# Decoder layer: attention, decayed recurrence and feed-forward with spline-interpolated weights

A Trainium2 kernel in Tile, and a series of changes to it. Each change is traced through the code, then its result is given.

The attention loop walks 32 steps, four groups of 512 tokens with two sequences and four head quads each: TensorE makes scores, transposes and weighted sums, VectorE and ScalarE take the maxima, exponentials and evictions, and GpSimd combines the feed-forward weight taps. Background work runs as generators: `units` (projections, output products, feed-forward inputs) advance inside `fill`, and `chains` (recurrence scans, norms, outcomes) advance one step per `slot`. The feed-forward loop then treats each group with `gate_up`, `gather`, `exact`, `into_sums` and `finish`, and `outcome` adds the residual, normalises and stores. `Ordered` keeps each engine's instructions in program order, while Tile adds the semaphores and hands out the pool slots, of which `row` has six and `mm` four.

## The inputs

The reference program's inputs, by name, type and shape:

~~~text
x: float32 [8, 256, 512]
ctx_2048: float32 [8, 256, 512]
L0_attn_Wq: float32 [512, 512]
L0_attn_Wk: float32 [512, 512]
L0_attn_Wv: float32 [512, 512]
L0_attn_Wo: float32 [512, 512]
L0_attn_Wdown: float32 [32, 32]
L0_attn_Wup: float32 [32, 32]
L0_xattn_decay: float32 [1, 16, 1]
L0_ffn_gate_cp: float32 [8134]
L0_ffn_up_cp: float32 [8134]
L0_ffn_down_cp: float32 [8134]
~~~

## The kernel

This version passes the check below.

~~~python
from contextlib import ExitStack
import numpy as np
import concourse.bass as bass
import concourse.tile as tile
from concourse import mybir
from concourse.masks import make_identity
from concourse._compat import with_exitstack
F32 = mybir.dt.float32
U32 = mybir.dt.uint32
AF = mybir.ActivationFunctionType
ALU = mybir.AluOpType
AX = mybir.AxisListType
PSUM = bass.MemoryType.PSUM
P = 128
B, T, D = 8, 256, 512
NH, DH = 16, 32
NT = B * T
DC = D // P
INTER = 2048
NCTRL = INTER * D * 10 // 1289
EPS = 1e-5
GT = 512
NG = NT // GT
TC = GT // P
ND = 4
NTILE = INTER // P
NSUM = 8
NSEG = 4
ROT = 244
WIN = 11
STEP, SPAN = 8, 129
RAW = 4 * WIN
K2 = 64
CH = 64
BASE = (
    (0, 0, 0, 0),
    (1, 1, 2, 1),
    (3, 3, 4, 4),
    (5, 5, 6, 6),
    (7, 7, 8, 8),
    (9, 9, 10, 9),
    (12, 11, 12, 11),
    (13, 13, 13, 13),
)
ALONE = (1070, 1135, 1477, 2003, 2025, 2047)
F32_MAX = float(np.finfo(np.float32).max)
def ffn_plan():
    n = INTER * D
    t = np.linspace(0.0, NCTRL - 1.0, n, dtype=np.float64)
    step = (NCTRL - 1.0) / (n - 1.0)
    period = (n - 1.0) / (NCTRL - 1.0)
    piece = np.clip(np.floor(t).astype(np.int64), 0, NCTRL - 2)
    first = (-(float(INTER) * np.arange(D))) % period
    first[first == 0] = period
    order = np.roll(np.argsort(first, kind="stable"), -ROT)
    outs, bounds = [], []
    exact = np.full(INTER, -1)
    for d in range(ND):
        rows = order[d * P : (d + 1) * P]
        lead = first[rows[0]]
        at = first[rows] + np.where(first[rows] < lead - 1e-9, period, 0.0)
        wins = []
        for j in range(-1, 18):
            b = np.clip(np.ceil(at + period * j - 1e-9).astype(int), 0, INTER)
            if b.max() > 0 and b.min() < INTER:
                wins.append((b.min(), b.max()))
                exact[b.min() : b.max()] = d
        outs.append(rows)
        bounds.append(wins)
    copies, perm = [], []
    for d in range(ND):
        todo = sorted(int(h) for h in outs[d])
        runs = []
        for r in range(26):
            m = [h for h in todo if h % 26 == r]
            while m:
                c = 1
                while c < len(m) and m[c] == m[0] + 26 * c:
                    c += 1
                runs.append((m[0], c))
                m = m[c:]
        runs.sort(key=lambda x: (x[1], x[0] // 26, x[0]))
        while runs:
            h0, c = runs.pop(0)
            best = []
            for nxt in [x for x in runs if x[1] == c]:
                dr, chain = nxt[0] - h0, [nxt]
                while (h0 + dr * (len(chain) + 1), c) in runs:
                    chain.append((h0 + dr * (len(chain) + 1), c))
                if len(chain) > len(best):
                    best = chain
            for x in best:
                runs.remove(x)
            dr = best[0][0] - h0 if best else 0
            copies.append((len(perm), h0, len(best) + 1, dr, c))
            for a in range(len(best) + 1):
                perm += [h0 + dr * a + 26 * m for m in range(c)]
        outs[d] = np.array(perm[d * P :])
    kg = piece.reshape(INTER, D)
    knots = [np.flatnonzero(np.diff(kg[i])) + 1 for i in range(INTER)]
    lows = [min(max(STEP * t - 1, 0), SPAN - WIN) for t in range(NTILE)]
    lows = [[a + SPAN * s for s in range(4)] for a in lows]
    may = [[t for t in range(NTILE) if all(any(a <= b <= a + WIN for a in lows[t]) for b in k)] for k in knots]
    segs = []
    for wins in bounds:
        edges = [0] + [x for w in wins for x in w] + [INTER]
        segs.append([(edges[2 * s], edges[2 * s + 1]) for s in range(len(wins) + 1)])
    seg_of = [
        np.array([next(s for s, (a, b) in enumerate(segs[d] + [(0, INTER)]) if a <= i < b) for i in range(INTER)])
        for d in range(ND)
    ]
    def covers(u, d):
        return range(BASE[u][d], BASE[u][d] + NSEG - (u == 0))
    def sums_for(i, d):
        if i in ALONE:
            return [0]
        return [u for u in range(NSUM) if all(e == d or seg_of[e][i] in covers(u, e) for e in range(ND))]
    room = P // ND // NSUM
    held = {(t, d, u): [] for t in range(NTILE) for d in range(ND) for u in range(NSUM)}
    choices = [
        [(t, d, u) for t in may[i] for d in ((exact[i],) if exact[i] >= 0 else range(ND)) for u in sums_for(i, d)]
        for i in range(INTER)
    ]
    def place(i, seen):
        for k in choices[i]:
            if k in seen:
                continue
            seen.add(k)
            if len(held[k]) < room:
                held[k].append(i)
                return True
            for other in list(held[k]):
                if any(k2 not in seen for k2 in choices[other]):
                    held[k].remove(other)
                    if place(other, seen):
                        held[k].append(i)
                        return True
                    held[k].append(other)
        return False
    for i in sorted(range(INTER), key=lambda i: len(choices[i])):
        assert place(i, set())
    def nodes(a, b):
        x = np.arange(a, b, dtype=np.float64)
        if b - a <= 4:
            at = np.concatenate([x, np.full(4 - len(x), float(a))])
            return at, np.eye(max(len(x), 1), 4)[: len(x)]
        at = (a + b - 1) / 2.0 - (b - 1 - a) / 2.0 * np.cos(np.pi * (np.arange(4) + 0.5) / 4)
        f = np.ones((len(x), 4))
        for k in range(4):
            for m in range(4):
                if m != k:
                    f[:, k] *= (x - at[m]) / (at[k] - at[m])
        return at, f
    def taps(sample, k):
        f = sample * step - k
        b = np.stack(
            [
                -0.5 * f + f**2 - 0.5 * f**3,
                1.0 - 2.5 * f**2 + 1.5 * f**3,
                0.5 * f + 2.0 * f**2 - 1.5 * f**3,
                -0.5 * f**2 + 0.5 * f**3,
            ]
        )
        return b, np.stack([np.clip(k + a, 0, NCTRL - 1) for a in (-1, 0, 1, 2)])
    parts = [
        np.array([sorted(held[t, d, u])[m] for d in range(ND) for m in range(room) for u in range(NSUM)])
        for t in range(NTILE)
    ]
    up_b = np.zeros((4, P, INTER // 2))
    up_i = np.zeros((4, P, INTER // 2), np.int64)
    mom = np.zeros((P, DC, 2, 64))
    for t in range(NTILE):
        places = [(np.arange(WIN)[:, None] + np.array(lows[t], dtype=np.float64)).reshape(-1)]
        inside = []
        edges = [0] + [x for a in lows[t] for x in (a, min(a + WIN, D))] + [D]
        for s in range(5):
            a, b = edges[2 * s], edges[2 * s + 1]
            inside.append(min(a, D - 1))
            at = np.full(4, float(inside[-1]))
            if b > a:
                at, f = nodes(a, b)
                for c in (s - 1, s):
                    lo, hi = max(a, c * P), min(b, (c + 1) * P)
                    if 0 <= c < DC and lo < hi:
                        mom[lo - c * P : hi - c * P, c, s - c, t :: NTILE] = f[lo - a : hi - a]
                assert a >= (s - 1) * P and b <= (s + 1) * P
            places.append(at)
        places = np.concatenate(places)
        rows = parts[t][None, :]
        within = np.concatenate([np.minimum(places[:RAW], D - 1).astype(int), np.repeat(inside, 4)])[:, None]
        b, i = taps(rows * D + places[:, None], piece[rows * D + within])
        b = b * (places < D)[None, :, None]
        at = slice(t % 2 * K2, (t % 2 + 1) * K2), slice(t // 2 * P, (t // 2 + 1) * P)
        up_b[:, at[0], at[1]], up_i[:, at[0], at[1]] = b, i
    fact = [[nodes(a, b) if b > a else (np.full(4, float(min(a, INTER - 1))), None) for a, b in s] for s in segs]
    dn_b = np.zeros((4, P, (NTILE + ND) * P))
    dn_i = np.zeros((4, P, (NTILE + ND) * P), np.int64)
    sums = np.zeros((P, NTILE, K2))
    alone = {}
    for t in range(NTILE):
        rows = parts[t]
        for d in range(ND):
            q = slice(d * 32, (d + 1) * 32)
            sample = outs[d][None, :] * INTER + rows[q, None]
            dn_b[:, q, t * P : (t + 1) * P], dn_i[:, q, t * P : (t + 1) * P] = taps(sample, piece[sample])
        for p, i in enumerate(rows):
            u = p % NSUM
            r = t % NSUM + NSUM * (p // NSUM)
            for d in range(ND):
                if d == p // 32:
                    continue
                s = seg_of[d][i]
                if i in ALONE:
                    free = [s for s in range(NSEG) if s not in covers(0, d) or segs[d][s][0] == segs[d][s][1]]
                    taken = alone.setdefault(d, [])
                    taken.append(i)
                    x = free[(len(taken) - 1) // 4] * 4 + (len(taken) - 1) % 4
                    sums[r, t // NSUM * NSUM + u, x * ND + d] = 1.0
                else:
                    x = (s - BASE[u][d]) * 4 + np.arange(4)
                    sums[r, t // NSUM * NSUM + u, x * ND + d] = fact[d][s][1][i - segs[d][s][0]]
    for u in range(NSUM):
        for d in range(ND):
            col = slice((NTILE + d) * P, (NTILE + d + 1) * P)
            for s in range(NSEG):
                a, b = segs[d][BASE[u][d] + s]
                at, inner = fact[d][BASE[u][d] + s][0], np.full(4, min(a, INTER - 1))
                if u == 0 and (s not in covers(0, d) or a == b):
                    at, inner = np.zeros(4), np.zeros(4, np.int64)
                    for k in range(min(4, len(alone[d]))):
                        at[k] = inner[k] = alone[d].pop(0)
                r = ((u % 2 * 16 + s * 4 + np.arange(4)) * 4 + u // 2)[:, None]
                c = np.arange(col.start, col.stop)[None, :]
                inner = piece[outs[d][None, :] * INTER + inner[:, None]]
                dn_b[:, r, c], dn_i[:, r, c] = taps(outs[d][None, :] * INTER + at[:, None], inner)
    assert not any(alone.values())
    return lows, mom, up_b, up_i, dn_b, dn_i, sums, copies, perm
def chunked(*parts):
    return np.ascontiguousarray(np.stack([a.reshape(4, P, -1, CH).transpose(2, 1, 0, 3) for a in parts], 2))
def blocks(a):
    o = np.zeros((P, P), np.float32)
    for j in range(0, P, DH):
        o[j : j + DH, j : j + DH] = a
    return o
class Ordered:
    class Engine:
        def __init__(self, tc, engine):
            self.tc, self.engine = tc, engine
        def __getattr__(self, name):
            f = getattr(self.engine, name)
            return lambda *a, **k: self.tc.keep_in_program_order(f(*a, **k))
    def __init__(self, tc):
        for name in ("tensor", "vector", "scalar", "gpsimd", "sync"):
            setattr(self, name, self.Engine(tc, getattr(tc.nc, name)))
@with_exitstack
def decoder_kernel(ctx: ExitStack, tc: tile.TileContext, x, xT, ctxT, wq, wkT, wvT, woT, wdownT, wup, decay, up_taps, down_taps, mom_f, sum_f, out, plan):
    nc = tc.nc
    scale = 1.0 / float(np.sqrt(DH))
    lows, copies = plan
    const = ctx.enter_context(tc.tile_pool(name="const", bufs=1, side="left"))
    small = ctx.enter_context(tc.tile_pool(name="small", bufs=4, side="left"))
    rows = ctx.enter_context(tc.tile_pool(name="rows", bufs=6, side="left"))
    ps_big = ctx.enter_context(tc.tile_pool(name="ps_big", bufs=4, space=PSUM))
    ps_mm = ctx.enter_context(tc.tile_pool(name="ps_mm", bufs=4, space=PSUM))
    ident = const.tile([P, P], F32, name="ident")
    make_identity(nc, ident)
    neghalf = const.tile([P, 4], F32, name="neghalf")
    nc.gpsimd.memset(neghalf, -0.5)
    x2 = const.tile([P, NT // P, D], F32, name="x2")
    wg = const.tile([P, INTER // 2], F32, name="wg")
    wu = const.tile([P, INTER // 2], F32, name="wu")
    wd = const.tile([P, (NTILE + ND) * P], F32, name="wd")
    done = ExitStack()
    last = done.enter_context(tc.tile_pool(name="last", bufs=1, side="right"))
    mid = ExitStack()
    att = mid.enter_context(tc.tile_pool(name="att", bufs=1, side="right"))
    first = ExitStack()
    early = first.enter_context(tc.tile_pool(name="early", bufs=1, side="right"))
    nc = Ordered(tc)
    units, chains = [], []
    def slot():
        for c in list(chains):
            if next(c, c) is c:
                chains.remove(c)
    def fill(n):
        for i in range(n):
            if units:
                next(units[0][1])
                units[0][2] -= 1
                if not units[0][2]:
                    units.pop(0)
            if i % 2:
                slot()
                some_taps()
    def norm_plain(h, s, o):
        nm = small.tile([P, 1], F32, tag="nm", name="nm")
        nc.vector.tensor_scalar(nm, s, -1.0 / D, None, ALU.mult)
        yield
        ss = small.tile([P, 1], F32, tag="ss", name="ss")
        nc.scalar.activation(o, h, AF.Square, bias=nm, accum_out=ss)
        yield
        va = small.tile([P, 1], F32, tag="va", name="va")
        nc.gpsimd.tensor_scalar(va, ss, 1.0 / D, EPS, ALU.mult, ALU.add)
        rs = small.tile([P, 1], F32, tag="rs", name="rs")
        nc.gpsimd.tensor_tensor(rs, va, neghalf[:, 0:1], ALU.pow)
        yield
        nc.vector.tensor_scalar(o, h, nm, rs, ALU.add, ALU.mult)
    def norm_wide(h, s, o):
        nm = small.tile([P, 1], F32, tag="nm", name="nm")
        nc.vector.tensor_scalar(nm, s, -1.0 / D, None, ALU.mult)
        mx = small.tile([P, 1], F32, tag="mx", name="mx")
        nc.vector.tensor_reduce(mx, h, AX.X, ALU.max, apply_absolute_value=True)
        yield
        nc.vector.tensor_scalar(mx, mx, 1.0, None, ALU.max)
        c = small.tile([P, 1], F32, tag="c", name="c")
        nc.vector.reciprocal(c, mx)
        nmc = small.tile([P, 1], F32, tag="nmc", name="nmc")
        nc.vector.tensor_tensor(nmc, nm, c, ALU.mult)
        ce = small.tile([P, 1], F32, tag="ce", name="ce")
        nc.vector.tensor_scalar(ce, c, c, EPS, ALU.mult, ALU.mult)
        t = small.tile([P, 1], F32, tag="t", name="t")
        nc.vector.tensor_scalar(t, mx, 2.0**-70, None, ALU.mult)
        yield
        ss = small.tile([P, 1], F32, tag="ss", name="ss")
        nc.scalar.activation(o, h, AF.Square, bias=nmc, scale=c, accum_out=ss)
        yield
        va = small.tile([P, 1], F32, tag="va", name="va")
        nc.vector.tensor_scalar(va, ss, 1.0 / D, ce, ALU.mult, ALU.add)
        rs = small.tile([P, 1], F32, tag="rs", name="rs")
        nc.gpsimd.tensor_tensor(rs, va, neghalf[:, 0:1], ALU.pow)
        tt = small.tile([P, 1], F32, tag="tt", name="tt")
        nc.vector.tensor_scalar(tt, t, t, ss, ALU.mult, ALU.mult)
        ok = small.tile([P, 1], F32, tag="ok", name="ok")
        nc.vector.tensor_scalar(ok, tt, F32_MAX * 2.0**-140, c, ALU.is_le, ALU.mult)
        yield
        rc = small.tile([P, 1], F32, tag="rc", name="rc")
        nc.vector.tensor_tensor(rc, rs, ok, ALU.mult)
        nc.vector.tensor_scalar(o, h, nm, rc, ALU.add, ALU.mult)
    folded, qkvs, rs, sums, xs, yTs = {}, {}, {}, {}, {}, {}
    def taps():
        todo = [(up_taps, s, (wg, wu)) for s in range(INTER // 2 // CH)]
        todo += [(down_taps, s, (wd,)) for s in range(wd.shape[1] // CH)]
        loaded = []
        for at in range(len(todo) + 1):
            if at < len(todo):
                src, s, ws = todo[at]
                c = att.tile([P, 3, 4, CH], F32, tag="taps", name="taps", bufs=2)
                nc.sync.dma_start(out=c[:, : len(ws) + 1], in_=src[s])
                loaded.append(c)
            if at:
                _, s, ws = todo[at - 1]
                c = loaded.pop(0)
                for j, w in enumerate(ws):
                    c4 = c[:, j + 1]
                    nc.gpsimd.tensor_tensor(c4, c4, c[:, 0], ALU.mult)
                    nc.gpsimd.tensor_tensor(c4[:, 0:2, :], c4[:, 0:2, :], c4[:, 2:4, :], ALU.add)
                    nc.gpsimd.tensor_tensor(w[:, s * CH : (s + 1) * CH], c4[:, 0, :], c4[:, 1, :], ALU.add)
            yield
    def some_taps():
        made[0] += 0.62
        while made[0] >= 1:
            made[0] -= 1
            next(weights, None)
    weights, made = taps(), [0]
    def group_tiles(g):
        pool, tag = (att, "odd") if g % 2 else (early, "even")
        return [pool.tile([P, DC, GT], F32, tag=f"{n}_{tag}", name=f"{n}_g") for n in "qkv"]
    def load_x(g):
        xT_g = early.tile([P, DC, GT], F32, tag="xT", name="xT_g")
        nc.sync.dma_start(out=xT_g, in_=xT[:, g * GT : (g + 1) * GT].rearrange("(c p) t -> p c t", p=P))
        return xT_g
    def evict_qkv(g, name, m, ps):
        o = qkvs[g]["qkv".index(name)][:, m, :]
        if name == "q":
            nc.scalar.mul(o, ps, scale)
        elif name == "k":
            nc.vector.tensor_copy(o, ps)
        else:
            nc.scalar.copy(o, ps)
    def project(g, name, m, xT_g):
        ps = ps_mm.tile([P, GT], F32, tag="mm", name=f"ps_{name}")
        for c in range(DC):
            if name == "v":
                lhsT, rhs = xT_g[:, c, m * P : (m + 1) * P], folded[name][:, c, :]
            else:
                lhsT, rhs = folded[name][:, c, m * P : (m + 1) * P], xT_g[:, c, :]
            nc.tensor.matmul(ps, lhsT=lhsT, rhs=rhs, start=(c == 0), stop=(c == DC - 1))
            if c < DC - 1:
                yield
        evict_qkv(g, name, m, ps)
        yield
    def projections(g, xT_g):
        qkvs[g] = group_tiles(g)
        return [[name, project(g, name, m, xT_g), DC] for name in "qkv" for m in range(DC)]
    def recur(n):
        r = last.tile([P, DC, T], F32, tag="r", name="r", bufs=2)
        nc.sync.dma_start(out=r, in_=ctxT[:, n * T : (n + 1) * T].rearrange("(c p) t -> p c t", p=P))
        rs[n] = r
        yield
        yield
        nc.gpsimd.tensor_tensor(r, r, r, ALU.mult)
        yield
        yield
        for ch in range(DC):
            nc.vector.tensor_tensor_scan(
                r[:, ch, :], dec[:, ch : ch + 1].to_broadcast([P, T]), r[:, ch, :], 0.0, ALU.mult, ALU.add
            )
            yield
    def scores(s):
        g, bb, quad = steps[s]
        qT, kT, _ = qkvs[g]
        t0 = bb * T
        sc = [ps_big.tile([P, 2, T], F32, tag="big", name="sc") for _ in range(4)]
        for qc in range(2):
            for j in range(4):
                at = slice(j * DH, (j + 1) * DH)
                nc.tensor.matmul(
                    sc[j][:, qc, :],
                    lhsT=qT[at, quad, t0 + qc * P : t0 + (qc + 1) * P],
                    rhs=kT[at, quad, t0 : t0 + T],
                    start=True,
                    stop=True,
                )
        return sc
    def exponentials(s, j, sc):
        g, bb, quad = steps[s]
        n = g * 2 + bb
        if n not in sums:
            sums[n] = small.tile([P, 2, NH], F32, tag="sums", name="sums")
        h = quad * 4 + j
        nmax = small.tile([P, 2], F32, tag="nmax", name="nmax")
        nc.vector.tensor_reduce(nmax, sc, AX.X, ALU.max, negate=True)
        e = att.tile([P, 2, T], F32, tag="e", name="e", bufs=6)
        for qc in range(2):
            nc.scalar.activation(
                e[:, qc, :], sc[:, qc, :], AF.Exp, bias=nmax[:, qc : qc + 1], accum_out=sums[n][:, qc, h : h + 1]
            )
        return e
    def transposed(e):
        tr = ps_mm.tile([P, 2, T], F32, tag="mm", name="tr_e")
        for kc in range(2):
            for qc in range(2):
                nc.tensor.transpose(tr[:, kc, qc * P : (qc + 1) * P], e[:, qc, kc * P : (kc + 1) * P], ident)
        return tr
    def evicted(tr, copy):
        eT = att.tile([P, 2, T], F32, tag="eT", name="eT", bufs=4)
        copy(eT, tr)
        return eT
    def weighted(s, eTs, av):
        g, bb, quad = steps[s]
        v_g = qkvs[g][2]
        for kc in range(2):
            for j in range(4):
                h = quad * 4 + j
                nc.tensor.matmul(
                    av[j * DH : (j + 1) * DH, quad % 2, :],
                    lhsT=v_g[:, bb * 2 + kc, h * DH : (h + 1) * DH],
                    rhs=eTs[j][:, kc, :],
                    start=(kc == 0),
                    stop=(kc == 1),
                )
    def load_rows(n):
        xs[n] = []
        for qc in range(2):
            x_t = rows.tile([P, D], F32, tag="row", name="x_t")
            r0 = (n * 2 + qc) * P
            nc.sync.dma_start(out=x_t, in_=x[r0 : r0 + P, :])
            xs[n].append(x_t)
    def output(n, qc):
        ps = ps_mm.tile([P, D], F32, tag="mm", name="ps_o")
        for c in range(DC):
            nc.tensor.matmul(
                ps,
                lhsT=yTs[n][c // 2][:, c % 2, qc * P : (qc + 1) * P],
                rhs=w_o[:, c, :],
                start=(c == 0),
                stop=(c == DC - 1),
            )
            if c < DC - 1:
                yield
        h1 = rows.tile([P, D], F32, tag="row", name="h1")
        s1 = small.tile([P, 1], F32, tag="s1", name="s1")
        nc.vector.scalar_tensor_tensor(h1, ps, 1.0, xs[n][qc], ALU.mult, ALU.add, accum_out=s1)
        chains.append(norms(n, qc, h1, s1))
        yield
    def norms(n, qc, h1, s1):
        x1 = rows.tile([P, D], F32, tag="row", name="x1")
        yield from norm_plain(h1, s1, x1)
        tr = ps_mm.tile([P, D], F32, tag="mm", name="tr_r")
        for c in range(DC):
            nc.tensor.transpose(tr[:, c * P : (c + 1) * P], rs[n][:, c, qc * P : (qc + 1) * P], ident)
        yield
        h2 = rows.tile([P, D], F32, tag="row", name="h2")
        s2 = small.tile([P, 1], F32, tag="s2", name="s2")
        nc.vector.scalar_tensor_tensor(h2, tr, 1.0, x1, ALU.add, ALU.mult, accum_out=s2)
        yield from norm_wide(h2, s2, x2[:, n * 2 + qc, :])
    bd_down = early.tile([P, P], F32, name="bd_down")
    bd_up = early.tile([P, P], F32, name="bd_up")
    dec = const.tile([P, DC], F32, name="dec")
    bd_qk = early.tile([P, P], F32, name="bd_qk")
    bd_vo = early.tile([P, P], F32, name="bd_vo")
    w_q = early.tile([P, DC, D], F32, name="w_q")
    w_k = early.tile([P, DC, D], F32, name="w_k")
    w_v = early.tile([P, DC, D], F32, name="w_v")
    w_o = last.tile([P, DC, D], F32, name="w_o")
    folded.update(q=w_q, k=w_k, v=w_v)
    xT_g = early.tile([P, DC, GT], F32, tag="xT", name="xT_g")
    for c in range(DC):
        nc.sync.dma_start(out=w_k[:, c, :], in_=wkT[c * P : (c + 1) * P, :])
        nc.scalar.dma_start(out=xT_g[:, c, :], in_=xT[c * P : (c + 1) * P, 0:GT])
    nc.scalar.dma_start(out=bd_down, in_=wdownT)
    nc.scalar.dma_start(out=bd_up, in_=wup)
    nc.scalar.dma_start(out=dec, in_=decay)
    raw_q = att.tile([P, DC, D], F32, tag="q_odd", name="raw_q")
    nc.sync.dma_start(out=raw_q, in_=wq.rearrange("(c p) i -> p c i", p=P))
    nc.sync.dma_start(out=w_v, in_=wvT.rearrange("(c p) i -> p c i", p=P))
    raw_o = att.tile([P, DC, D], F32, tag="k_odd", name="raw_o")
    nc.sync.dma_start(out=raw_o, in_=woT.rearrange("(c p) i -> p c i", p=P))
    NQ = NH // 4
    steps = [(g, bb, quad) for g in range(NG) for bb in range(GT // T) for quad in range(NQ)]
    qkvs[0] = group_tiles(0)
    ks = [ps_big.tile([P, GT], F32, tag="big", name="ps_k0") for _ in range(DC)]
    for c in range(DC):
        for m in range(DC):
            nc.tensor.matmul(
                ks[m], lhsT=w_k[:, c, m * P : (m + 1) * P], rhs=xT_g[:, c, :], start=(c == 0), stop=(c == DC - 1)
            )
    ps = ps_mm.tile([P, 2, P], F32, tag="mm", name="ps_bd")
    nc.tensor.matmul(ps[:, 0, :], lhsT=bd_down, rhs=bd_down, start=True, stop=True)
    nc.tensor.matmul(ps[:, 1, :], lhsT=bd_up, rhs=bd_down, start=True, stop=True)
    nc.vector.tensor_copy(bd_qk, ps[:, 0, :])
    nc.scalar.copy(bd_vo, ps[:, 1, :])
    for m in range(DC):
        evict_qkv(0, "k", m, ks[m])
    for m in range(DC):
        ps = ps_mm.tile([P, D], F32, tag="mm", name="ps_wq")
        for o in range(DC):
            nc.tensor.matmul(
                ps[:, o * P : (o + 1) * P], lhsT=raw_q[:, o, m * P : (m + 1) * P], rhs=bd_qk, start=True, stop=True
            )
        (nc.vector.tensor_copy if m % 2 else nc.scalar.copy)(w_q[:, m, :], ps)
    for name in "qv":
        for m in range(DC):
            for _ in project(0, name, m, xT_g):
                pass
    xT_g = load_x(1)
    chains.append(recur(0))
    sc = scores(0)
    es = [exponentials(0, j, sc[j]) for j in range(4)]
    for m in range(DC):
        ps = ps_mm.tile([P, D], F32, tag="mm", name="ps_wo")
        nc.tensor.matmul(ps, lhsT=bd_vo, rhs=raw_o[:, m, :], start=True, stop=True)
        (nc.vector.tensor_copy if m % 2 else nc.scalar.copy)(w_o[:, m, :], ps)
    slot()
    ffn = {}
    def open_inputs():
        pool = ctx.enter_context(tc.tile_pool(name="inputs", bufs=1, side="left"))
        ffn["pool"] = pool
        ffn["mom"] = mid.enter_context(tc.tile_pool(name="mom", bufs=1, side="right"))
        ffn["dram"] = ctx.enter_context(tc.tile_pool(name="dram", bufs=2, space=bass.MemoryType.DRAM))
        ffn["mf"] = pool.tile([P, DC, 2, K2], F32, name="mf")
        nc.sync.dma_start(out=ffn["mf"], in_=mom_f)
    xgs = {}
    def inputs(b):
        pool, mf = ffn["pool"], ffn["mf"]
        xt = pool.tile([P, DC, GT], F32, tag="x2T", name="x2T")
        xd = ffn["dram"].tile([4 * SPAN, GT], F32, tag="xd", name="xd")
        md = ffn["dram"].tile([1, 20 * NTILE, GT], F32, tag="md", name="md")
        xg = pool.tile([P, NTILE // 2, GT], F32, tag="xg", name="xg", bufs=2)
        xgs[b] = xg
        for c in range(DC):
            tr = ps_mm.tile([P, GT], F32, tag="mm", name="tr_x2")
            for t in range(TC):
                nc.tensor.transpose(tr[:, t * P : (t + 1) * P], x2[:, b * TC + t, c * P : (c + 1) * P], ident)
            (nc.vector.tensor_copy if c % 2 else nc.scalar.copy)(xt[:, c, :], tr)
            nc.gpsimd.dma_start(out=xd[c : 4 * (P - 1 - c) + c + 1 : 4, :], in_=xt[c:, c, :])
            if c:
                row = 4 * (SPAN - c) + c - 1
                nc.sync.dma_start(out=xd[row : row + 4 * c - 3 : 4, :], in_=xt[:c, c, :])
            yield
        past = SPAN * ND - D
        nc.sync.dma_start(out=xd[4 * (SPAN - past) + 3 :: 4, :], in_=xt[:past, 0, :])
        for h, odd, n, j0 in ((0, 0, NTILE // 2 - 1, 1), (1, NTILE - 1, NTILE // 2 - 1, 0)):
            for t, m, j in ((odd, 1, odd // 2), (2 * j0 + h, n, j0)):
                step = 4 * (lows[t + 2][0] - lows[t][0]) if m > 1 else 0
                from_ = bass.AP(xd.tensor, xd.offset + 4 * lows[t][0] * GT, [[GT, RAW], [step * GT, m], [1, GT]])
                nc.sync.dma_start(out=xg[h * K2 : h * K2 + RAW, j : j + m, :], in_=from_)
        mo = ffn["mom"].tile([P, ND, GT], F32, tag="fin", name="mom")
        ps = {}
        for c in range(DC):
            for s in (c, c + 1):
                if s // 2 not in ps:
                    ps[s // 2] = ps_mm.tile([P, GT], F32, tag="mm", name="ps_mom")
                at = slice(s % 2 * K2, (s % 2 + 1) * K2)
                nc.tensor.matmul(
                    ps[s // 2][at, :],
                    lhsT=mf[:, c, s - c, :],
                    rhs=xt[:, c, :],
                    start=(s == c + 1 or c == 0),
                    stop=(s == c or c == DC - 1),
                )
            if c == 1:
                nc.vector.tensor_copy(mo[:, 0, :], ps[0])
            if c == DC - 1:
                nc.vector.tensor_copy(mo[:, 1, :], ps[1])
                nc.scalar.copy(mo[:K2, 2, :], ps[2][:K2, :])
                nc.gpsimd.dma_start(out=md[:, : 2 * P].rearrange("h (c p) t -> (h p) c t", p=P), in_=mo[:, :2, :])
                nc.gpsimd.dma_start(out=md[0, 2 * P :], in_=mo[:K2, 2, :])
                for h in range(2):
                    to = h * K2 + RAW
                    from_ = bass.AP(md.tensor, md.offset + h * GT, [[NTILE * GT, 20], [2 * GT, NTILE // 2], [1, GT]])
                    nc.sync.dma_start(out=xg[to : to + 20], in_=from_)
            yield
    pending = None
    for s, (g, bb, quad) in enumerate(steps):
        n = g * 2 + bb
        if quad == 0 and bb == 0:
            if g + 1 < NG:
                units += projections(g + 1, xT_g)
            else:
                first.close()
                open_inputs()
                units += [["i", inputs(0), 2 * DC], ["i", inputs(1), 2 * DC]]
        if quad == 0 and n:
            load_rows(n - 1)
            o = [["o", output(n - 1, qc), DC] for qc in range(2)]
            if bb and g + 1 < NG:
                units[1:1] = o[:1]
                units.append(o[1])
            else:
                units[1:1] = o
            chains.append(recur(n))
        more = s + 1 < len(steps)
        if more and steps[s + 1][0] != g:
            while any(u[0] != "o" for u in units):
                fill(4)
            if g + 2 < NG:
                xT_g = load_x(g + 2)
        if more:
            sc = scores(s + 1)
        after = []
        def ahead(j):
            if more:
                after.append(exponentials(s + 1, j, sc[j]))
        if quad % 2:
            rec = small.tile([P, 2, 8], F32, tag="rec", name="rec")
            nc.vector.reciprocal(rec, sums[n][:, :, quad // 2 * 8 : quad // 2 * 8 + 8])
            wide = att.tile([P, 2, 8, DH], F32, tag="wide", name="wide")
            nc.vector.tensor_copy(wide, rec.unsqueeze(3).to_broadcast([P, 2, 8, DH]))
        tr0 = transposed(es[0])
        ahead(0)
        eTs = [evicted(tr0, nc.vector.tensor_copy)]
        tr1 = transposed(es[1])
        tr2 = transposed(es[2])
        if pending is not None:
            y, av = pending
            nc.vector.tensor_tensor(y, av, y, ALU.mult)
            pending = None
        eTs.append(evicted(tr1, nc.scalar.copy))
        ahead(1)
        eTs.append(evicted(tr2, nc.vector.tensor_copy))
        fill(2)
        tr3 = transposed(es[3])
        ahead(2)
        eTs.append(evicted(tr3, nc.scalar.copy))
        ahead(3)
        fill(6 if g + 1 < NG else 2)
        if quad % 2:
            tr = ps_mm.tile([P, 2, T], F32, tag="mm", name="tr_rec")
            for q in range(2):
                for qc in range(2):
                    nc.tensor.transpose(
                        tr[:, q, qc * P : (qc + 1) * P],
                        wide[:, qc, q * 4 : q * 4 + 4, :].rearrange("p h r -> p (h r)"),
                        ident,
                    )
            y = last.tile([P, 2, T], F32, tag="yT", name="yT", bufs=4)
            nc.scalar.copy(y, tr)
            yTs.setdefault(n, []).append(y)
        else:
            av = ps_mm.tile([P, 2, T], F32, tag="mm", name="av")
        weighted(s, eTs, av)
        if quad % 2:
            pending = y, av
        es = after
    y, av = pending
    nc.vector.tensor_tensor(y, av, y, ALU.mult)
    nc.scalar.activation(neghalf[:, 3:4], neghalf[:, 2:3], AF.Silu)
    for _ in weights:
        pass
    mid.close()
    load_rows(NG * 2 - 1)
    units += [["o", output(NG * 2 - 1, qc), DC] for qc in range(2)]
    work = ctx.enter_context(tc.tile_pool(name="work", bufs=2, side="left"))
    sf = work.tile([P, NTILE, K2], F32, name="sf", bufs=1)
    nc.sync.dma_start(out=sf, in_=sum_f)
    made[0] = -1e9
    inters, ys, sorted_, xps, nats = {}, {}, {}, {}, {}
    def gate_up(b, j):
        pgs, pus = [], []
        for w, pool, tag, to in ((wg, ps_mm, "mm", pgs), (wu, ps_big, "big", pus)):
            for h in range(2):
                at = slice(h * K2, (h + 1) * K2)
                ps = pool.tile([P, GT], F32, tag=tag, name="pg" if w is wg else "pu")
                nc.tensor.matmul(ps, lhsT=w[at, j * P : (j + 1) * P], rhs=xgs[b][at, j, :], start=True, stop=True)
                to.append(ps)
        for h in range(2):
            sg = work.tile([P, GT], F32, tag="sg", name="sg")
            nc.scalar.activation(sg, pgs[h], AF.Silu)
            inter = work.tile([P, GT], F32, tag="inter", name="inter", bufs=NTILE)
            nc.vector.tensor_tensor(inter, pus[h], sg, ALU.mult)
            inters[b, 2 * j + h] = inter
    def gather(b, t):
        g, r = t // NSUM, t % NSUM
        if not r:
            nats[b, g] = work.tile([P, NSUM, GT], F32, tag=f"nat{g}", name="nat", bufs=1)
        nc.sync.dma_start(out=nats[b, g][r::NSUM], in_=inters[b, t])
    def exact(b, t):
        if t == 0:
            ys[b] = [ps_big.tile([P, GT], F32, tag="big", name=f"y{d}") for d in range(ND)]
        for d in range(ND):
            q = slice(d * 32, (d + 1) * 32)
            nc.tensor.matmul(
                ys[b][d], lhsT=wd[q, t * P : (t + 1) * P], rhs=inters[b, t][q, :], start=(t == 0), stop=False
            )
    def into_sums(b, v):
        if v == 0:
            sorted_[b] = late.tile([P, ND, GT], F32, tag="fin", name="fin")
        acc = ps_mm.tile([P, GT], F32, tag="mm", name="ps_s")
        for g in range(NTILE // NSUM):
            for a in range(2):
                u = 2 * v + a
                nc.tensor.matmul(
                    acc[a * K2 : (a + 1) * K2, :],
                    lhsT=sf[:, g * NSUM + u, :],
                    rhs=nats[b, g][:, u, :],
                    start=(g == 0),
                    stop=(g == NTILE // NSUM - 1),
                )
        o = work.tile([P, GT], F32, tag="inter", name="sum", bufs=NTILE)
        (nc.vector.tensor_copy if v % 2 else nc.scalar.copy)(o, acc)
        nc.sync.dma_start(out=sorted_[b][v::ND], in_=o)
    def finish(b):
        y = late.tile([P, ND, GT], F32, tag="ys", name="ys")
        for d in range(ND):
            nc.tensor.matmul(
                ys[b][d],
                lhsT=wd[:, (NTILE + d) * P : (NTILE + d + 1) * P],
                rhs=sorted_[b][:, d, :],
                start=False,
                stop=True,
            )
            (nc.vector.tensor_copy if d % 2 else nc.scalar.copy)(y[:, d, :], ys[b][d])
        ys[b] = y
    def outcome(b, t):
        tr = ps_mm.tile([P, D], F32, tag="mm", name="tr_y")
        for d in range(ND):
            nc.tensor.transpose(tr[:, d * P : (d + 1) * P], ys[b][:, d, t * P : (t + 1) * P], ident)
        yield
        h3 = rows.tile([P, D], F32, tag="row", name="h3")
        s3 = small.tile([P, 1], F32, tag="s3", name="s3")
        nc.vector.scalar_tensor_tensor(h3, tr, 1.0, xps[b][:, t, :], ALU.mult, ALU.add, accum_out=s3)
        o = rows.tile([P, D], F32, tag="row", name="o")
        yield from norm_plain(h3, s3, o)
        r0 = (b * TC + t) * P
        nc.sync.dma_start(out=out[r0 : r0 + P, :], in_=o)
    def residual(b):
        xp = late.tile([P, TC, D], F32, tag="x2p", name="x2p")
        xps[b] = xp
        i = 0
        for at, h0, n, dr, m in copies:
            for a in range(n):
                nc.gpsimd.tensor_copy(
                    xp[:, :, at + a * m : at + (a + 1) * m],
                    x2[:, b * TC : (b + 1) * TC, h0 + dr * a : h0 + dr * a + 26 * (m - 1) + 1 : 26],
                )
                i += 1
                if i % 6 == 0:
                    yield
    def settle():
        while chains:
            slot()
    for b in range(NG):
        for j in range(NTILE // 2):
            gate_up(b, j)
            gather(b, 2 * j)
            gather(b, 2 * j + 1)
            if b:
                slot()
        if b == 0:
            fill(2 * DC)
        if 0 < b < NG - 1:
            units.append(["i", inputs(b + 1), 2 * DC])
        fill(4)
        for t in range(NTILE):
            exact(b, t)
            if b and t in (5, 6, 7, 8):
                chains.append(outcome(b - 1, t - 5))
            slot()
            if b == 0 and t < 5:
                slot()
            if b == 0 and t == 4:
                settle()
                done.close()
                late = ffn["mom"] = ctx.enter_context(tc.tile_pool(name="late", bufs=1, side="right"))
            if t in (2, 3, 4, 5):
                fill(1)
            if t == 9:
                settle()
                chains.append(residual(b))
                for v in range(NSUM // 2):
                    into_sums(b, v)
        assert not units
        finish(b)
    for t in range(TC):
        chains.append(outcome(NG - 1, t))
        slot()
    settle()
    mid.close()
def kernel(
    x,
    ctx_2048,
    L0_attn_Wq,
    L0_attn_Wk,
    L0_attn_Wv,
    L0_attn_Wo,
    L0_attn_Wdown,
    L0_attn_Wup,
    L0_xattn_decay,
    L0_ffn_gate_cp,
    L0_ffn_up_cp,
    L0_ffn_down_cp,
):
    import concourse.bacc as bacc
    from concourse.bass_utils import run_bass_kernel_spmd
    x = np.asarray(x).reshape(NT, D)
    lows, mom, up_b, up_i, dn_b, dn_i, sums, copies, perm = ffn_plan()
    pad = np.zeros((4, P, -dn_b.shape[2] % CH))
    dn_b, dn_i = np.concatenate([dn_b, pad], 2), np.concatenate([dn_i, pad.astype(np.int64)], 2)
    ins = {
        "x": x,
        "xT": x.T,
        "ctxT": np.asarray(ctx_2048).reshape(NT, D).T,
        "wq": L0_attn_Wq,
        "wkT": np.asarray(L0_attn_Wk).T,
        "wvT": np.asarray(L0_attn_Wv).T,
        "woT": np.asarray(L0_attn_Wo).T,
        "wdownT": blocks(np.asarray(L0_attn_Wdown).T),
        "wup": blocks(L0_attn_Wup),
        "decay": np.repeat(np.asarray(L0_xattn_decay).reshape(NH), DH).reshape(DC, P).T,
        "up_taps": chunked(up_b.astype(np.float32), np.asarray(L0_ffn_gate_cp)[up_i], np.asarray(L0_ffn_up_cp)[up_i]),
        "down_taps": chunked(dn_b.astype(np.float32), np.asarray(L0_ffn_down_cp)[dn_i]),
        "mom_f": mom.astype(np.float32),
        "sum_f": sums.astype(np.float32),
    }
    nc = bacc.Bacc("TRN2", target_bir_lowering=False, num_devices=1)
    arrays, args = {}, []
    for name, a in ins.items():
        a = np.ascontiguousarray(a)
        arrays[f"in_{name}"] = a
        args.append(nc.dram_tensor(f"in_{name}", a.shape, mybir.dt.from_np(a.dtype), kind="ExternalInput").ap())
    args.append(nc.dram_tensor("out_0", (NT, D), F32, kind="ExternalOutput").ap())
    with tile.TileContext(nc) as tc:
        decoder_kernel(tc, *args, (lows, copies))
    r = run_bass_kernel_spmd(nc, [arrays], core_ids=[0])
    return r.results[0]["out_0"][:, np.argsort(perm)].reshape(B, T, D)
~~~

## The check

Each version is built for the chip and then run in the instruction-level simulator with its race detector on. The run must end, and the outputs must be finite and agree with the reference within bounds. A version can fail by a data race (a PSUM bank conflict among them), a semaphore race, a deadlock, NaN or inf, wrong values, a read of memory that it has not written, or a refusal by the build. The simulator fills memory that was never written with NaN and refuses most reads of bytes that still belong to an earlier tile. Tile gives a tile its slot at its first write; tiles of one tag take their slots in the order in which the code first writes them, while other ready work may be reordered; a deadlock over slots is found when the kernel is built.

## Change 1, to the kernel above

~~~diff
--- before.py
+++ after.py
@@ -752,6 +752,32 @@
             )
             (nc.vector.tensor_copy if d % 2 else nc.scalar.copy)(y[:, d, :], ys[b][d])
         ys[b] = y
+    def last_finish(b):
+        y = late.tile([P, ND, GT], F32, tag="ys", name="ys")
+        acc, ys[b] = ys[b], y
+        chain = [outcome(b, t) for t in range(TC)]
+        def close(d, h):
+            at = slice(h * T, (h + 1) * T)
+            nc.tensor.matmul(
+                acc[d][:, at],
+                lhsT=wd[:, (NTILE + d) * P : (NTILE + d + 1) * P],
+                rhs=sorted_[b][:, d, at],
+                start=False,
+                stop=True,
+            )
+            (nc.vector.tensor_copy if d % 2 else nc.scalar.copy)(y[:, d, at], acc[d][:, at])
+        def on(*ts):
+            for t in ts:
+                next(chain[t], None)
+        for d in range(ND):
+            close(d, 0)
+        close(0, 1)
+        close(1, 1)
+        on(0)
+        close(2, 1)
+        on(0, 1, 0)
+        close(3, 1)
+        on(2, 3, 0, 1, 1, 2, 1, 2, 3, 2, 3, 3, 0, 1, 2, 3)
     def outcome(b, t):
         tr = ps_mm.tile([P, D], F32, tag="mm", name="tr_y")
         for d in range(ND):
@@ -811,11 +837,11 @@
                 for v in range(NSUM // 2):
                     into_sums(b, v)
         assert not units
-        finish(b)
-    for t in range(TC):
-        chains.append(outcome(NG - 1, t))
-        slot()
-    settle()
+        if b == NG - 1:
+            settle()
+            last_finish(b)
+        else:
+            finish(b)
     mid.close()
 def kernel(
     x,
~~~

The change replaces the last group's `finish` and closing `outcome` loop with `last_finish`, which closes each accumulator in two column halves and steps four `outcome` generators in a fixed interleaving. Two things are to be checked: whether every `row` tile that `on` orders can get one of its six slots from work placed earlier in program order, and whether each half of `acc[d]` holds its complete sum when copied.

`outcome` takes five steps: transposes into `tr`; `h3` written on VectorE; the `Square` that first writes `o`; `va` and `rs`; the closing `nc.vector.tensor_scalar(o, h, nm, rs, ALU.add, ALU.mult)` with the store. Reading the `on` calls in order, the `row` first writes are `h3` and `o` of generator 0, of 1 and of 2, then `h3` of 3 at the ninth entry of the last call. Every fifth step lies in that call's closing `0, 1, 2, 3`.

So six tiles hold the six slots when the seventh is due, and the earliest of them to be released is `h3` of 0, in generator 0's fifth step. That step and the write of generator 3's `h3` are both VectorE instructions, and `Ordered` puts the write first. The write waits for a slot; the release waits behind the write.

`exact` sums 16 products over 512 columns, and `close(d, h)` adds the last product to its 256 columns, with `stop=True`, directly before copying them. On the chip, each half is complete. The slots alone deadlock the kernel.

Verdict: it deadlocks.

Result: the version deadlocked.

~~~text
DeadlockException: Deadlock detected!
Tile h3_5822 (needed by I-5824, InstTensorScalarPtr from kernel.py::251) is waiting for a slot of tag 'row' of pool 'rows' (bufs=6); all of that tag's slots are held by h3_5773, h3_5802, h3_5810, o_5776, o_5805, o_5813.
If the tiles on a line above must be live at the same time, raise bufs= for their tag or give some of them another tag.
  line 889, in kernel: with tile.TileContext(nc) as tc:
~~~

## Change 2, to the kernel above

~~~diff
--- before.py
+++ after.py
@@ -516,6 +516,11 @@
     nc.sync.dma_start(out=w_v, in_=wvT.rearrange("(c p) i -> p c i", p=P))
     raw_o = att.tile([P, DC, D], F32, tag="k_odd", name="raw_o")
     nc.sync.dma_start(out=raw_o, in_=woT.rearrange("(c p) i -> p c i", p=P))
+    idle = rows.tile([P, D], F32, tag="row", name="idle")
+    nc.vector.memset(idle, 1.0)
+    ps = ps_mm.tile([P, D], F32, tag="mm", name="ps_idle")
+    for n in (D, D, D // 2):
+        nc.tensor.matmul(ps[:, :n], lhsT=idle[:, :P], rhs=idle[:, :n], start=True, stop=True)
     NQ = NH // 4
     steps = [(g, bb, quad) for g in range(NG) for bb in range(GT // T) for quad in range(NQ)]
     qkvs[0] = group_tiles(0)
@@ -560,7 +565,20 @@
         ffn["dram"] = ctx.enter_context(tc.tile_pool(name="dram", bufs=2, space=bass.MemoryType.DRAM))
         ffn["mf"] = pool.tile([P, DC, 2, K2], F32, name="mf")
         nc.sync.dma_start(out=ffn["mf"], in_=mom_f)
-    xgs = {}
+    xgs, reads = {}, []
+    def windows(xd, xt, xg):
+        past = SPAN * ND - D
+        nc.sync.dma_start(out=xd[4 * (SPAN - past) + 3 :: 4, :], in_=xt[:past, 0, :])
+        for h, odd, n, j0 in ((0, 0, NTILE // 2 - 1, 1), (1, NTILE - 1, NTILE // 2 - 1, 0)):
+            for t, m, j in ((odd, 1, odd // 2), (2 * j0 + h, n, j0)):
+                step = 4 * (lows[t + 2][0] - lows[t][0]) if m > 1 else 0
+                from_ = bass.AP(xd.tensor, xd.offset + 4 * lows[t][0] * GT, [[GT, RAW], [step * GT, m], [1, GT]])
+                nc.sync.dma_start(out=xg[h * K2 : h * K2 + RAW, j : j + m, :], in_=from_)
+    def moments(md, xg):
+        for h in range(2):
+            to = h * K2 + RAW
+            from_ = bass.AP(md.tensor, md.offset + h * GT, [[NTILE * GT, 20], [2 * GT, NTILE // 2], [1, GT]])
+            nc.sync.dma_start(out=xg[to : to + 20], in_=from_)
     def inputs(b):
         pool, mf = ffn["pool"], ffn["mf"]
         xt = pool.tile([P, DC, GT], F32, tag="x2T", name="x2T")
@@ -578,13 +596,10 @@
                 row = 4 * (SPAN - c) + c - 1
                 nc.sync.dma_start(out=xd[row : row + 4 * c - 3 : 4, :], in_=xt[:c, c, :])
             yield
-        past = SPAN * ND - D
-        nc.sync.dma_start(out=xd[4 * (SPAN - past) + 3 :: 4, :], in_=xt[:past, 0, :])
-        for h, odd, n, j0 in ((0, 0, NTILE // 2 - 1, 1), (1, NTILE - 1, NTILE // 2 - 1, 0)):
-            for t, m, j in ((odd, 1, odd // 2), (2 * j0 + h, n, j0)):
-                step = 4 * (lows[t + 2][0] - lows[t][0]) if m > 1 else 0
-                from_ = bass.AP(xd.tensor, xd.offset + 4 * lows[t][0] * GT, [[GT, RAW], [step * GT, m], [1, GT]])
-                nc.sync.dma_start(out=xg[h * K2 : h * K2 + RAW, j : j + m, :], in_=from_)
+        if b > 1:
+            reads.append(lambda: windows(xd, xt, xg))
+        else:
+            windows(xd, xt, xg)
         mo = ffn["mom"].tile([P, ND, GT], F32, tag="fin", name="mom")
         ps = {}
         for c in range(DC):
@@ -606,10 +621,10 @@
                 nc.scalar.copy(mo[:K2, 2, :], ps[2][:K2, :])
                 nc.gpsimd.dma_start(out=md[:, : 2 * P].rearrange("h (c p) t -> (h p) c t", p=P), in_=mo[:, :2, :])
                 nc.gpsimd.dma_start(out=md[0, 2 * P :], in_=mo[:K2, 2, :])
-                for h in range(2):
-                    to = h * K2 + RAW
-                    from_ = bass.AP(md.tensor, md.offset + h * GT, [[NTILE * GT, 20], [2 * GT, NTILE // 2], [1, GT]])
-                    nc.sync.dma_start(out=xg[to : to + 20], in_=from_)
+                if b > 1:
+                    reads.append(lambda: moments(md, xg))
+                else:
+                    moments(md, xg)
             yield
     pending = None
     for s, (g, bb, quad) in enumerate(steps):
@@ -781,21 +796,23 @@
         while chains:
             slot()
     for b in range(NG):
+        if 0 < b < NG - 1:
+            units.append(["i", inputs(b + 1), 2 * DC])
         for j in range(NTILE // 2):
             gate_up(b, j)
             gather(b, 2 * j)
             gather(b, 2 * j + 1)
             if b:
                 slot()
+                fill(1)
         if b == 0:
             fill(2 * DC)
-        if 0 < b < NG - 1:
-            units.append(["i", inputs(b + 1), 2 * DC])
-        fill(4)
+        while reads:
+            reads.pop(0)()
         for t in range(NTILE):
             exact(b, t)
-            if b and t in (5, 6, 7, 8):
-                chains.append(outcome(b - 1, t - 5))
+            if b and t < TC:
+                chains.append(outcome(b - 1, t))
             slot()
             if b == 0 and t < 5:
                 slot()
@@ -803,9 +820,7 @@
                 settle()
                 done.close()
                 late = ffn["mom"] = ctx.enter_context(tc.tile_pool(name="late", bufs=1, side="right"))
-            if t in (2, 3, 4, 5):
-                fill(1)
-            if t == 9:
+            if t == 7:
                 settle()
                 chains.append(residual(b))
                 for v in range(NSUM // 2):
~~~

The change adds idle matmuls at the start, spreads `inputs(b + 1)` over the gate/up loop with its later reads deferred through `reads`, and moves `outcome` and `residual` earlier. Two things are to be checked: whether `xd`, `md`, `xt` and `xg` are still the right live tiles when `windows` and `moments` run, and whether `residual` has written all of `xps[b]` before `outcome` reads it.

`inputs(b + 1)` has eight yields and the gate/up loop gives it eight `fill(1)` calls, so both lambdas are queued, `windows` first, and `reads` is emptied before the first `exact`. Each call has its own frame, so the lambdas name that call's tiles. The next one-slot `x2T` tile is written only in the following gate/up loop. `xg` has two slots: group 2's `xg` takes group 0's, last read by `gate_up(0, 7)`, and group 3's takes group 1's, last read by `gate_up(1, 7)`. The tiles are right.

`26 * 2048` samples are 413 knot periods of 128.93 plus 0.55, so the at most 20 outputs of one residue modulo 26 span 10.5 of a period's 128.93 samples. Four cuts, 128 outputs apart, break each residue at most once: at most 52 copies, nine steps of six. `residual(b)` gets eight slots at `t` 8 to 15 and eight in the next gate/up loop before an `outcome` enters. For the last group the ninth step falls in the first closing slot; `outcome` reads `xps` on its second step.

Verdict: it passes the check.

Result: the version passed the check.

## Change 3, on top of change 2

~~~diff
--- before.py
+++ after.py
@@ -205,7 +205,7 @@
             dn_b[:, q, t * P : (t + 1) * P], dn_i[:, q, t * P : (t + 1) * P] = taps(sample, piece[sample])
         for p, i in enumerate(rows):
             u = p % NSUM
-            r = t % NSUM + NSUM * (p // NSUM)
+            r = (t // 2 + NSUM * (p // NSUM) + P // 2) % P
             for d in range(ND):
                 if d == p // 32:
                     continue
@@ -215,10 +215,10 @@
                     taken = alone.setdefault(d, [])
                     taken.append(i)
                     x = free[(len(taken) - 1) // 4] * 4 + (len(taken) - 1) % 4
-                    sums[r, t // NSUM * NSUM + u, x * ND + d] = 1.0
+                    sums[r, t % 2 * NSUM + u, x * ND + d] = 1.0
                 else:
                     x = (s - BASE[u][d]) * 4 + np.arange(4)
-                    sums[r, t // NSUM * NSUM + u, x * ND + d] = fact[d][s][1][i - segs[d][s][0]]
+                    sums[r, t % 2 * NSUM + u, x * ND + d] = fact[d][s][1][i - segs[d][s][0]]
     for u in range(NSUM):
         for d in range(ND):
             col = slice((NTILE + d) * P, (NTILE + d + 1) * P)
@@ -229,7 +229,7 @@
                     at, inner = np.zeros(4), np.zeros(4, np.int64)
                     for k in range(min(4, len(alone[d]))):
                         at[k] = inner[k] = alone[d].pop(0)
-                r = ((u % 2 * 16 + s * 4 + np.arange(4)) * 4 + u // 2)[:, None]
+                r = (((u + 1) % 2 * 16 + s * 4 + np.arange(4)) * 4 + u // 2)[:, None]
                 c = np.arange(col.start, col.stop)[None, :]
                 inner = piece[outs[d][None, :] * INTER + inner[:, None]]
                 dn_b[:, r, c], dn_i[:, r, c] = taps(outs[d][None, :] * INTER + at[:, None], inner)
@@ -710,7 +710,7 @@
     sf = work.tile([P, NTILE, K2], F32, name="sf", bufs=1)
     nc.sync.dma_start(out=sf, in_=sum_f)
     made[0] = -1e9
-    inters, ys, sorted_, xps, nats = {}, {}, {}, {}, {}
+    inters, ys, sorted_, xps, nats, pair = {}, {}, {}, {}, {}, [None]
     def gate_up(b, j):
         pgs, pus = [], []
         for w, pool, tag, to in ((wg, ps_mm, "mm", pgs), (wu, ps_big, "big", pus)):
@@ -719,6 +719,7 @@
                 ps = pool.tile([P, GT], F32, tag=tag, name="pg" if w is wg else "pu")
                 nc.tensor.matmul(ps, lhsT=w[at, j * P : (j + 1) * P], rhs=xgs[b][at, j, :], start=True, stop=True)
                 to.append(ps)
+        inter = work.tile([P, 2, GT], F32, tag="inter", name="inter", bufs=NTILE // 2)
         for h in range(2):
             sg = work.tile([P, GT], F32, tag="sg", name="sg")
             nc.scalar.activation(sg, pgs[h], AF.Silu)
@@ -748,13 +749,16 @@
                 nc.tensor.matmul(
                     acc[a * K2 : (a + 1) * K2, :],
                     lhsT=sf[:, g * NSUM + u, :],
-                    rhs=nats[b, g][:, u, :],
+                    rhs=nats[b][:, u, g, :],
                     start=(g == 0),
                     stop=(g == NTILE // NSUM - 1),
                 )
-        o = work.tile([P, GT], F32, tag="inter", name="sum", bufs=NTILE)
+        if v % 2 == 0:
+            pair[0] = work.tile([P, 2, GT], F32, tag="inter", name="sum", bufs=NTILE // 2)
+        o = pair[0][:, v % 2, :]
         (nc.vector.tensor_copy if v % 2 else nc.scalar.copy)(o, acc)
-        nc.sync.dma_start(out=sorted_[b][v::ND], in_=o)
+        nc.sync.dma_start(out=sorted_[b][K2 + v :: ND], in_=o[:K2])
+        nc.sync.dma_start(out=sorted_[b][v:K2:ND], in_=o[K2:])
     def finish(b):
         y = late.tile([P, ND, GT], F32, tag="ys", name="ys")
         for d in range(ND):
@@ -778,7 +782,7 @@
         o = rows.tile([P, D], F32, tag="row", name="o")
         yield from norm_plain(h3, s3, o)
         r0 = (b * TC + t) * P
-        nc.sync.dma_start(out=out[r0 : r0 + P, :], in_=o)
+        (nc.gpsimd if b + 1 < NG else nc.sync).dma_start(out=out[r0 : r0 + P, :], in_=o)
     def residual(b):
         xp = late.tile([P, TC, D], F32, tag="x2p", name="x2p")
         xps[b] = xp
@@ -800,8 +804,7 @@
             units.append(["i", inputs(b + 1), 2 * DC])
         for j in range(NTILE // 2):
             gate_up(b, j)
-            gather(b, 2 * j)
-            gather(b, 2 * j + 1)
+            gather(b, j)
             if b:
                 slot()
                 fill(1)
~~~

The change pairs `inter` and sum tiles, calls `gather` once per pair, renumbers the rows of `sums` and `dn_b`, and splits the `sorted_` store in two. Two things are to be checked: whether `gate_up` and `gather` fill `nats` under the key and layout that `into_sums` reads, and whether the swapped halves of `sorted_` match the row order of `dn_b`.

`gate_up` now makes a `[P, 2, GT]` tile before its loop over `h`, under tag `inter` of pool `work` with `bufs=NTILE // 2`, which is 8. Inside the loop the old line still stands: `inter = work.tile([P, GT], F32, tag="inter", name="inter", bufs=NTILE)`, which asks for 16. Tiles of one tag share one set of `bufs` slots, so one tag cannot have both counts. The clash comes in `gate_up(0, 0)` at `h` = 0, and the build refuses it.

A second fault lies behind it. `gather` is unchanged but called with 0 to 7, so `g` is always 0 and only `nats[b, 0]` is filled, while `into_sums` reads `nats[b][:, u, g, :]`. That is reached only at `t == 7` of `exact`, after eight `gate_up` calls.

The swapped halves agree. Even `u` sits in `o[:K2]` and lands on row `K2 + v + 4x`, which is `((u + 1) % 2 * 16 + x) * 4 + u // 2`. Odd `u` lands on `v + 4x`, matching the same formula. The layer still cannot be built.

Verdict: the build refuses it.

Result: the version was refused by the build.

~~~text
AssertionError: In a pool, same tags must have the same bufs, align_bytes and offset, but bufs 16 != 8 or align_bytes 32 != 32 or offset None != None for inter
  line 882, in kernel: decoder_kernel(tc, *args, (lows, copies))
  line 806, in decoder_kernel: gate_up(b, j)
  line 726, in gate_up: inter = work.tile([P, GT], F32, tag="inter", name="inter", bufs=NTILE)
~~~

## Change 4, on top of change 2

~~~diff
--- before.py
+++ after.py
@@ -260,8 +260,9 @@
     const = ctx.enter_context(tc.tile_pool(name="const", bufs=1, side="left"))
     small = ctx.enter_context(tc.tile_pool(name="small", bufs=4, side="left"))
     rows = ctx.enter_context(tc.tile_pool(name="rows", bufs=6, side="left"))
-    ps_big = ctx.enter_context(tc.tile_pool(name="ps_big", bufs=4, space=PSUM))
     ps_mm = ctx.enter_context(tc.tile_pool(name="ps_mm", bufs=4, space=PSUM))
+    scored = ExitStack()
+    ps_big = scored.enter_context(tc.tile_pool(name="ps_big", bufs=4, space=PSUM))
     ident = const.tile([P, P], F32, name="ident")
     make_identity(nc, ident)
     neghalf = const.tile([P, 4], F32, name="neghalf")
@@ -292,12 +293,12 @@
             if i % 2:
                 slot()
                 some_taps()
-    def norm_plain(h, s, o):
+    def norm_plain(h, s, o, other=None):
         nm = small.tile([P, 1], F32, tag="nm", name="nm")
         nc.vector.tensor_scalar(nm, s, -1.0 / D, None, ALU.mult)
         yield
         ss = small.tile([P, 1], F32, tag="ss", name="ss")
-        nc.scalar.activation(o, h, AF.Square, bias=nm, accum_out=ss)
+        nc.scalar.activation(o if other is None else other, h, AF.Square, bias=nm, accum_out=ss)
         yield
         va = small.tile([P, 1], F32, tag="va", name="va")
         nc.gpsimd.tensor_scalar(va, ss, 1.0 / D, EPS, ALU.mult, ALU.add)
@@ -706,17 +707,21 @@
     mid.close()
     load_rows(NG * 2 - 1)
     units += [["o", output(NG * 2 - 1, qc), DC] for qc in range(2)]
+    scored.close()
+    ps_big = ctx.enter_context(tc.tile_pool(name="ps_four", bufs=1, space=PSUM))
     work = ctx.enter_context(tc.tile_pool(name="work", bufs=2, side="left"))
     sf = work.tile([P, NTILE, K2], F32, name="sf", bufs=1)
     nc.sync.dma_start(out=sf, in_=sum_f)
     made[0] = -1e9
-    inters, ys, sorted_, xps, nats = {}, {}, {}, {}, {}
+    inters, ys, sorted_, xps, nats, late_chains, ups = {}, {}, {}, {}, {}, [], {}
     def gate_up(b, j):
         pgs, pus = [], []
-        for w, pool, tag, to in ((wg, ps_mm, "mm", pgs), (wu, ps_big, "big", pus)):
+        if not j:
+            ups[b] = ps_big.tile([P, 4, GT], F32, tag="big4", name="pu")
+        for w, to in ((wg, pgs), (wu, pus)):
             for h in range(2):
                 at = slice(h * K2, (h + 1) * K2)
-                ps = pool.tile([P, GT], F32, tag=tag, name="pg" if w is wg else "pu")
+                ps = ps_mm.tile([P, GT], F32, tag="mm", name="pg") if w is wg else ups[b][:, j % 2 * 2 + h, :]
                 nc.tensor.matmul(ps, lhsT=w[at, j * P : (j + 1) * P], rhs=xgs[b][at, j, :], start=True, stop=True)
                 to.append(ps)
         for h in range(2):
@@ -732,12 +737,17 @@
         nc.sync.dma_start(out=nats[b, g][r::NSUM], in_=inters[b, t])
     def exact(b, t):
         if t == 0:
-            ys[b] = [ps_big.tile([P, GT], F32, tag="big", name=f"y{d}") for d in range(ND)]
-        for d in range(ND):
-            q = slice(d * 32, (d + 1) * 32)
-            nc.tensor.matmul(
-                ys[b][d], lhsT=wd[q, t * P : (t + 1) * P], rhs=inters[b, t][q, :], start=(t == 0), stop=False
-            )
+            ys[b] = ps_big.tile([P, ND, TC, P], F32, tag="big4", name="y")
+        for c in range(TC):
+            for d in range(ND):
+                q = slice(d * 32, (d + 1) * 32)
+                nc.tensor.matmul(
+                    ys[b][:, d, c, :],
+                    lhsT=inters[b, t][q, c * P : (c + 1) * P],
+                    rhs=wd[q, t * P : (t + 1) * P],
+                    start=(t == 0 and c == 0),
+                    stop=(t == NTILE - 1 and c == TC - 1),
+                )
     def into_sums(b, v):
         if v == 0:
             sorted_[b] = late.tile([P, ND, GT], F32, tag="fin", name="fin")
@@ -754,7 +764,7 @@
                 )
         o = work.tile([P, GT], F32, tag="inter", name="sum", bufs=NTILE)
         (nc.vector.tensor_copy if v % 2 else nc.scalar.copy)(o, acc)
-        nc.sync.dma_start(out=sorted_[b][v::ND], in_=o)
+        nc.gpsimd.dma_start(out=sorted_[b][v::ND], in_=o)
     def finish(b):
         y = late.tile([P, ND, GT], F32, tag="ys", name="ys")
         for d in range(ND):
@@ -775,10 +785,9 @@
         h3 = rows.tile([P, D], F32, tag="row", name="h3")
         s3 = small.tile([P, 1], F32, tag="s3", name="s3")
         nc.vector.scalar_tensor_tensor(h3, tr, 1.0, xps[b][:, t, :], ALU.mult, ALU.add, accum_out=s3)
-        o = rows.tile([P, D], F32, tag="row", name="o")
-        yield from norm_plain(h3, s3, o)
+        yield from norm_plain(h3, s3, h3, tr)
         r0 = (b * TC + t) * P
-        nc.sync.dma_start(out=out[r0 : r0 + P, :], in_=o)
+        nc.sync.dma_start(out=out[r0 : r0 + P, :], in_=h3)
     def residual(b):
         xp = late.tile([P, TC, D], F32, tag="x2p", name="x2p")
         xps[b] = xp
@@ -798,21 +807,23 @@
     for b in range(NG):
         if 0 < b < NG - 1:
             units.append(["i", inputs(b + 1), 2 * DC])
+            fill(DC)
         for j in range(NTILE // 2):
             gate_up(b, j)
             gather(b, 2 * j)
             gather(b, 2 * j + 1)
             if b:
+                if late_chains:
+                    chains.append(late_chains.pop(0))
                 slot()
-                fill(1)
+            if b and j == 2:
+                fill(DC)
         if b == 0:
             fill(2 * DC)
         while reads:
             reads.pop(0)()
         for t in range(NTILE):
             exact(b, t)
-            if b and t < TC:
-                chains.append(outcome(b - 1, t))
             slot()
             if b == 0 and t < 5:
                 slot()
@@ -826,10 +837,9 @@
                 for v in range(NSUM // 2):
                     into_sums(b, v)
         assert not units
+        settle()
         finish(b)
-    for t in range(TC):
-        chains.append(outcome(NG - 1, t))
-        slot()
+    chains += late_chains
     settle()
     mid.close()
 def kernel(
~~~

The change puts the up products and the down accumulators in four-bank `big4` tiles that share one slot, swaps the operands in `exact`, squares into `tr`, and takes outcomes from `late_chains`. Two things are to be checked: whether `finish` indexes `ys[b]` in the layout that `exact` writes, and whether an `outcome` for every group and token block enters `late_chains` so that all of `out` is written.

`exact` makes `ys[b]` a `[P, ND, TC, P]` tile and writes `ys[b][:, d, c, :]` with `inters` as `lhsT`: 128 tokens on the partitions, then output quarter, token block and 128 outputs along the free dimension. `finish` is unchanged and still writes `ys[b][d]`. That index now falls on dimension 0, the partitions, and leaves a `[4, 4, 128]` view whose leading size is 4. A matmul gives `lhsT.T @ rhs`, and `wd[:, (NTILE + d) * P : (NTILE + d + 1) * P]` has 128 columns, so the output needs 128 partitions. The layouts disagree, and the build refuses the first matmul of `finish(0)`, at `d` = 0.

`late_chains` starts as `[]`. Its uses are the `pop(0)` in the gate/up loop and `chains += late_chains`; no line adds to it. The diff removes both `chains.append(outcome(...))` lines, so none of the 16 outcomes, four groups of four blocks, would run, and `out` would never be stored. This second fault would show only in a run; `finish(0)` ends the build before that.

Verdict: the build refuses it.

Result: the version was refused by the build.

~~~text
AssertionError: matmul output partition dimension mismatch: expected 128 (lhsT free dimension), but got 4
  line 889, in kernel: decoder_kernel(tc, *args, (lows, copies))
  line 841, in decoder_kernel: finish(b)
  line 771, in finish: nc.tensor.matmul(
  line 251, in <lambda>: return lambda *a, **k: self.tc.keep_in_program_order(f(*a, **k))
~~~

## Change 5, on top of change 2

~~~diff
--- before.py
+++ after.py
@@ -636,15 +636,23 @@
                 first.close()
                 open_inputs()
                 units += [["i", inputs(0), 2 * DC], ["i", inputs(1), 2 * DC]]
+        if n and quad == (0 if g + 1 < NG else 2):
+            if g + 1 < NG or not bb:
+                load_rows(n - 1)
+            chains.append(recur(n))
         if quad == 0 and n:
-            load_rows(n - 1)
             o = [["o", output(n - 1, qc), DC] for qc in range(2)]
-            if bb and g + 1 < NG:
+            if bb and g + 2 == NG:
+                units += o
+            elif bb and g + 2 < NG:
                 units[1:1] = o[:1]
                 units.append(o[1])
+            elif g + 1 == NG and not bb:
+                units[-1:-1] = o
             else:
+                if g + 1 == NG:
+                    load_rows(n - 1)
                 units[1:1] = o
-            chains.append(recur(n))
         more = s + 1 < len(steps)
         if more and steps[s + 1][0] != g:
             while any(u[0] != "o" for u in units):
@@ -679,7 +687,7 @@
         ahead(2)
         eTs.append(evicted(tr3, nc.scalar.copy))
         ahead(3)
-        fill(6 if g + 1 < NG else 2)
+        fill((6, 6, 5, 3)[g])
         if quad % 2:
             tr = ps_mm.tile([P, 2, T], F32, tag="mm", name="tr_rec")
             for q in range(2):
~~~

The change reschedules the attention loop's background work, moving `load_rows`, `recur` and the `output` units for the last groups and setting the `fill` count per group. Two things are to be checked: whether `xs[n]` is loaded and `rs[n]` fully scanned before `output` and `norms` use them, and whether each new `yT`, `row` and `r` tile gets a slot freed without waiting on later-ordered work.

Counting steps from 0, a step of group 3 makes five fills and two slots. Steps 24 and 25 give `inputs(0)` eight fills and `output(5, 0)` two; its fourth `next`, which reads `xs[5]`, is the twelfth fill, in step 26 after `load_rows(5)`. `output(5, 1)` comes behind it, and every other output is queued after the load of its rows. `recur` ends its scans on its eighth `next`, and `norms` reads `rs` on its fourth. `recur(6)`, from step 26, gets there in step 29 as `norms(6, 0)` takes its first. `recur(7)` gets four slots in steps 30 and 31 and four in `fill(2 * DC)`; `norms(7, 0)` takes its fourth one slot later.

`output(4)` ends in step 23 (49 + 8 + 7 = 64 fills) and `output(5)` in step 27, before steps 25 and 29 write `yT`. `norms(4, 1)` and `norms(5, 1)` transpose `rs` in steps 25 and 28, before the `r` loads of steps 26 and 30. Up to the last `norms`, `row` peaks at six: at the `h1` of `output(5, 1)` in step 27 and of `output(7, 1)`, whose write is the last read of an `x_t`, and after `load_rows(6)`, where `norms(4, 1)` releases its `h2` before the next is written.

Verdict: it passes the check.

Result: the version passed the check.
